# A change to a kernel

A Trainium2 kernel in Tile for eight cores. Each change is traced through the code before it is run; then its result is given, and at the end why.

## The inputs

From the reference program:

~~~python
kernel_name = 'mk_seq_postln_d1_jaxref_r8_30e129'
~~~

The reference program's inputs, by name, type and shape, before any split over the cores:

~~~text
L0_attn_x: bfloat16 [16, 512, 128]
L0_attn_w_qkv: bfloat16 [128, 384]
L0_attn_b_qkv: bfloat16 [384]
L0_attn_w_proj: bfloat16 [128, 128]
L0_attn_b_proj: bfloat16 [128]
L0_ffn_attn_nw: bfloat16 [128]
L0_ffn_attn_nb: bfloat16 [128]
L0_ffn_wg: bfloat16 [128, 8]
L0_ffn_inter_w: bfloat16 [8, 128, 512]
L0_ffn_inter_b: bfloat16 [8, 512]
L0_ffn_output_w: bfloat16 [8, 512, 128]
L0_ffn_output_b: bfloat16 [8, 128]
L0_ffn_res_inter_w: bfloat16 [128, 512]
L0_ffn_res_inter_b: bfloat16 [512]
L0_ffn_res_output_w: bfloat16 [512, 128]
L0_ffn_res_output_b: bfloat16 [128]
L0_ffn_res_coef: bfloat16 [128, 2]
~~~

## The kernel

This version passes the check below.

~~~python
import math
from contextlib import ExitStack, nullcontext
import concourse.tile as tile
from concourse import bass, mybir
from concourse.libnrt import (
    PhysicalAddress,
    get_dma_mask_from_physical,
    logical_to_physical_core_id,
)
F32 = mybir.dt.float32
BF = mybir.dt.bfloat16
F16 = mybir.dt.float16
I32 = mybir.dt.int32
ALU = mybir.AluOpType
AF = mybir.ActivationFunctionType
AX = mybir.AxisListType
NE = 8
NB = 15
ND = NB - NE
SL = NB * 64
CAP = 1024
ISQ = 128.0 ** -0.5
GROUP = [list(range(8))]
def input_shard_spec():
    cores = ("core_a", "core_b", "hbm")
    return {"L0_attn_x": (cores, None, None), "L0_ffn_inter_w": (cores, None, None),
            "L0_ffn_inter_b": (cores, None), "L0_ffn_output_w": (cores, None, None)}
def kernel(tc, ins, outs):
    nc = tc.nc
    V, S, G, PE, SP = nc.vector, nc.scalar, nc.gpsimd, nc.tensor, nc.sync
    out = outs[0]
    x = ins["L0_attn_x"]
    pid = nc.vector.partition_id()
    with ExitStack() as es:
        cp = es.enter_context(tc.tile_pool(name="const", bufs=1))
        wp = es.enter_context(tc.tile_pool(name="work", bufs=2))
        pp = es.enter_context(tc.psum_pool(name="ps", bufs=4))
        def ct(shape, dt, name):
            return cp.tile(shape, dt, name=name)
        def wt(shape, dt, name, bufs=None):
            return wp.tile(shape, dt, name=name)
        def ps(b, shape=(128, 512), dt=F32):
            return pp.tile(list(shape), dt, name=f"ps{b}", bufs=2 if b == "x" else 3)
        cnt_mine = ct([16, NE], F32, "cnt_mine")
        cnt_all = ct([16, 8, NE], F32, "cnt_all")
        recv = ct([128, 8, 2, 512], BF, "recv")
        xb = [ct([128, 4, 128], BF, f"xb{b}") for b in range(2)]
        SP.dma_start(out=xb[0][:], in_=x[0].rearrange("(p j) d -> p j d", j=4))
        wqkv = ct([128, 384], BF, "wqkv")
        S.dma_start(out=wqkv[:], in_=ins["L0_attn_w_qkv"][:, :])
        wpj = ct([128, 128], BF, "wpj")
        S.dma_start(out=wpj[:], in_=ins["L0_attn_w_proj"][:, :])
        bcol = ct([128, 3], BF, "bcol")
        SP.dma_start(out=bcol[:], in_=ins["L0_attn_b_qkv"].rearrange("(c p) -> p c", p=128))
        bprow = ct([1, 128], BF, "bprow")
        S.dma_start(out=bprow[:], in_=ins["L0_attn_b_proj"].rearrange("(o d) -> o d", o=1))
        SP.dma_start(out=xb[1][:], in_=x[1].rearrange("(p j) d -> p j d", j=4))
        ncol = ct([128, 2], BF, "ncol")
        SP.dma_start(out=ncol[:, 0:1], in_=ins["L0_ffn_attn_nw"].rearrange("(p o) -> p o", o=1))
        SP.dma_start(out=ncol[:, 1:2], in_=ins["L0_ffn_attn_nb"].rearrange("(p o) -> p o", o=1))
        w1r = ct([128, 512], BF, "w1r")
        SP.dma_start(out=w1r[:], in_=ins["L0_ffn_inter_w"][0])
        b1 = ct([1, 512], BF, "b1")
        SP.dma_start(out=b1[:], in_=ins["L0_ffn_inter_b"][:, :])
        Wm = ct([128, 1024], BF, "Wm")
        S.dma_start(out=Wm[:, 512:1024].rearrange("p (c m) -> p c m", c=4),
                    in_=ins["L0_ffn_output_w"][0].rearrange("(c p) m -> p c m", p=128))
        W = ct([128, NE, 1024], BF, "W")
        Wf = W[:].rearrange("p e i -> p (e i)")
        wgc = ct([128, 10], BF, "wgc")
        SP.dma_start(out=wgc[:, 0:8], in_=ins["L0_ffn_wg"][:, :])
        SP.dma_start(out=wgc[:, 8:10], in_=ins["L0_ffn_res_coef"][:, :])
        rb1 = ct([1, 512], BF, "rb1")
        SP.dma_start(out=rb1[:], in_=ins["L0_ffn_res_inter_b"].rearrange("(o d) -> o d", o=1))
        rw1r = ct([128, 512], BF, "rw1r")
        SP.dma_start(out=rw1r[:], in_=ins["L0_ffn_res_inter_w"][:, :])
        onesbf = ct([128, 128], BF, "onesbf")
        V.memset(onesbf[:], 1.0)
        identbf = ct([128, 128], BF, "identbf")
        G.affine_select(out=identbf[:], in_=onesbf[:], pattern=[[1, 128]], compare_op=ALU.is_equal,
                        fill=0.0, base=0, channel_multiplier=-1)
        ident32 = ct([128, 128], F32, "ident32")
        V.tensor_copy(ident32[:], identbf[:])
        ident16 = ct([128, 128], F16, "ident16")
        V.tensor_copy(ident16[:], identbf[:])
        ones32 = ct([16, 128], F32, "ones32")
        V.memset(ones32[:], 1.0 / 16.0)
        epsc = ct([128, 3], F32, "epsc")
        V.memset(epsc[:, 0:1], 1e-5)
        V.memset(epsc[:, 1:2], 1e-17)
        V.memset(epsc[:, 2:3], -math.log(2.0))
        avg32 = ct([128, 128], F32, "avg32")
        V.memset(avg32[:], 1.0 / 128.0)
        m64 = ct([128, NE], F32, "m64")
        V.memset(m64[:], -64.0)
        erank = ct([128, NE], F32, "erank")
        G.iota(erank[:], pattern=[[-1, NE]], base=NE, channel_multiplier=0, allow_small_or_imprecise_dtypes=True)
        lstrict = ct([128, 128], BF, "lstrict")
        G.affine_select(out=lstrict[:], in_=onesbf[:], pattern=[[1, 128]], compare_op=ALU.is_gt,
                        fill=0.0, base=0, channel_multiplier=-1)
        lincl = ct([128, 128], BF, "lincl")
        G.affine_select(out=lincl[:], in_=onesbf[:], pattern=[[1, 128]], compare_op=ALU.is_ge,
                        fill=0.0, base=0, channel_multiplier=-1)
        def late_setup():
            with tc.issue_after(state[0]["wgf"].ins):
                G.dma_start(out=rw2[:], in_=ins["L0_ffn_res_output_w"].rearrange("(c p) m -> p c m", p=128))
                G.iota(e64[:], pattern=[[64, NE]], base=0, channel_multiplier=0, allow_small_or_imprecise_dtypes=True)
                G.iota(kend[:], pattern=[[64, ND], [-64, NE]], base=448 - 64, channel_multiplier=0,
                       allow_small_or_imprecise_dtypes=True)
                G.iota(pidx[:], pattern=[[0, 1]], base=0, channel_multiplier=1, allow_small_or_imprecise_dtypes=True)
                G.iota(iota_s[:], pattern=[[1, SL]], base=0, channel_multiplier=0, allow_small_or_imprecise_dtypes=True)
                G.iota(sidx[:], pattern=[[128, 8]], base=0, channel_multiplier=1, allow_small_or_imprecise_dtypes=True)
                G.dma_start(out=rb2[:], in_=ins["L0_ffn_res_output_b"].rearrange("(o d) -> o d", o=1))
                G.dma_start(out=b2[0:8, :], in_=ins["L0_ffn_output_b"][:, :])
                for b in range(2):
                    state[b]["eoT1"] = wt([128, 512], BF, "eoT1")
                    G.memset(state[b]["eoT1"][:, 448:512], 0.0)
                G.memset(mhalf[:], -0.5)
                G.memset(phalf[:], 0.5)
                G.memset(rtab[:, 0:8], 1.0)
                G.memset(rtab[:, 8:16], 0.0)
        rw1 = ct([128, 512], BF, "rw1")
        rw2 = ct([128, 4, 128], BF, "rw2")
        rb2 = ct([1, 128], BF, "rb2")
        rb2b = ct([128, 128], F32, "rb2b")
        b2 = ct([128, 128], BF, "b2")
        V.memset(b2[:], 0.0)
        iota_s = ct([128, SL], F16, "iota_s")
        sidx = ct([128, 8], F32, "sidx")
        kend = ct([128, ND, NE], F32, "kend")
        e64 = ct([128, NE], F32, "e64")
        pidx = ct([128, 1], F32, "pidx")
        mhalf = ct([128, 8], F32, "mhalf")
        phalf = ct([128, 8], F32, "phalf")
        rtab = ct([16, 16], F32, "rtab")
        ncf = ct([128, 2], F32, "ncf")
        nw, nb = ncf[:, 0:1], ncf[:, 1:2]
        dcol = ct([128, 1], F32, "dcol")
        fa = ct([128, 128], BF, "fa")
        avgbf = ct([1, 128], BF, "avgbf")
        V.memset(avgbf[:], 1.0 / 128)
        mv_all = ct([128, 2, 4, 2], F32, "mv_all")
        L_all = ct([128, 2, 4, 10], F32, "L_all")
        m8_all = ct([128, 2, 4], F32, "m8_all")
        wgf = ct([128, 10], F32, "wgf")
        wgn = ct([128, 10], F32, "wgn")
        lb = ct([128, 10], F32, "lb")
        S.preload_act_table_set("natural_log_exp_and_others")
        wT = ct([128, 3, 128], BF, "wT")
        p0 = ps("x", (128, 3, 128), BF)
        for i in range(3):
            PE.transpose(p0[:, i], wqkv[:, i * 128:(i + 1) * 128], identbf[:])
        V.tensor_copy(wT[:], p0[:])
        p1 = ps("x", (128, 512))
        PE.matmul(p1[:, 0:128], lhsT=wT[:, 0], rhs=wT[:, 1], start=True, stop=True)
        PE.matmul(p1[:, 128:256], lhsT=wT[:, 2], rhs=wpj[:], start=True, stop=True)
        mq16 = ct([128, 128], F16, "mq16")
        wvp16 = ct([128, 128], F16, "wvp16")
        cb = ct([128, 1], F32, "cb")
        cvb = ct([128, 128], F32, "cvb")
        V.tensor_copy(mq16[:], p1[:, 0:128])
        S.copy(wvp16[:], p1[:, 128:256])
        p2 = ps("x", (128, 512))
        PE.matmul(p2[:, 256:257], lhsT=wT[:, 1], rhs=bcol[:, 0:1], start=True, stop=True)
        V.tensor_copy(cb[:], p2[:, 256:257])
        PE.matmul(p2[:, 384:512], lhsT=bcol[:, 2:3].to_broadcast([128, 128]), rhs=wpj[:], start=True, stop=False)
        PE.matmul(p2[:, 384:512], lhsT=onesbf[0:1, :], rhs=bprow[:], start=False, stop=True)
        V.tensor_copy(cvb[:], p2[:, 384:512])
        state = [dict(), dict()]
        order = dict(prev=None, cur=None)
        def section(after=None):
            order["prev"] = after or order["cur"]
        def mm(*args, **kw):
            with tc.issue_after(order["prev"].ins) if order["prev"] else nullcontext():
                order["cur"] = PE.matmul(*args, **kw)
            return order["cur"]
        def tr(*args, **kw):
            with tc.issue_after(order["prev"].ins) if order["prev"] else nullcontext():
                order["cur"] = PE.transpose(*args, **kw)
            return order["cur"]
        def scores(b):
            st = state[b]
            xT = wt([128, 512], F16, "xT")
            pt = ps(b, (128, 512), BF)
            for j in range(4):
                PE.transpose(pt[:, j * 128:(j + 1) * 128], xb[b][:, j], identbf[:])
            V.tensor_copy(xT[:], pt[:])
            g16 = wt([128, 512], F16, "g16")
            pg = ps(b)
            PE.matmul(pg[:], lhsT=mq16[:], rhs=xT[:], start=True, stop=True)
            S.activation(g16[:], pg[:], AF.Identity, bias=cb[:])
            v16 = wt([128, 4, 129], F16, "v16")
            V.memset(v16[:, :, 128:129], 1.0)
            nmax = wt([128, 4], BF, "nmax")
            for q in range(4):
                if q == 3 and b == 0:
                    project_v(0, xT, v16, st["pq"][2])
                pq = ps(b)
                with tc.issue_after(state[0]["pq"][2].ins) if b else nullcontext():
                    st.setdefault("pq", []).append(
                        PE.matmul(pq[:], lhsT=g16[:, q * 128:(q + 1) * 128], rhs=xT[:], start=True, stop=True))
                with tc.issue_after(state[0]["last_max"].ins) if b else nullcontext():
                    st["last_max"] = V.tensor_reduce(nmax[:, q:q + 1], pq[:], axis=AX.X, op=ALU.max, negate=True)
            st.update(xT=xT, g16=g16, v16=v16, nmax=nmax)
        def project_v(b, xT, v16, after):
            pv = ps("x", (128, 4, 128))
            with tc.issue_after(after.ins):
                for k in range(4):
                    PE.matmul(pv[:, k], lhsT=xT[:, k * 128:(k + 1) * 128], rhs=wvp16[:], start=True, stop=True)
            S.copy(v16[:, :, 0:128], pv[:])
        def softmax(b):
            st = state[b]
            xT, g16, v16, nmax = st["xT"], st["g16"], st["v16"], st["nmax"]
            pT = wt([128, 4, 512], F16, "pT")
            for k in range(4):
                pk = ps(b)
                h = k - 2
                with tc.issue_after(state[0]["yT_t"][h].ins if b else state[1]["pq"][3].ins) if h + b > 0 and h >= 0 else nullcontext():
                    PE.matmul(pk[:], lhsT=xT[:, k * 128:(k + 1) * 128], rhs=g16[:], start=True, stop=False)
                for q in range(4):
                    st["last_pk"] = PE.matmul(pk[:, q * 128:(q + 1) * 128], lhsT=nmax[:, q:q + 1].to_broadcast([128, 128]),
                                              rhs=identbf[:], start=False, stop=(q == 3))
                with tc.issue_after(state[0]["rr_exp"].ins) if b and h >= 0 else nullcontext():
                    st["last_exp"] = S.activation(pT[:, k], pk[:], AF.Exp, scale=ISQ)
            st["pT"] = pT
        def values(b):
            st = state[b]
            pT, v16, xcv = st["pT"], st["v16"], st["xcv_t"]
            y = wt([128, 4, 128], F32, "y")
            rs = wt([128, 4], F32, "rs")
            bst = wt([128, 4, 6], F32, "bst")
            mv = mv_all[:, b]
            for h in range(2):
                pa = ps(b, (128, 2, 256))
                for i in range(2):
                    j = 2 * h + i
                    for k in range(4):
                        with tc.issue_after(state[0]["yT_t"][1].ins) if b else nullcontext():
                            PE.matmul(pa[:, i, 0:129], lhsT=pT[:, k, j * 128:(j + 1) * 128], rhs=v16[:, k],
                                      start=(k == 0), stop=(k == 3))
                V.reciprocal(rs[:, 2 * h:2 * h + 2], pa[:, :, 128])
                for i in range(2):
                    j = 2 * h + i
                    V.scalar_tensor_tensor(y[:, j], pa[:, i, 0:128], rs[:, j:j + 1], xcv[:, j],
                                           op0=ALU.mult, op1=ALU.add)
                    V.bn_stats(bst[:, j], y[:, j])
                    st["last_aggr"] = V.bn_aggr(mv[:, j], bst[:, j])
            st.update(y=y, mv=mv)
        def logits(b):
            st = state[b]
            y, mv = st["y"], st["mv"]
            lv = wt([128, 4], F32, "lv")
            rr = wt([128, 4], F32, "rr")
            if b == 0:
                S.activation(lv[:], mv[:, :, 1], AF.Ln, bias=epsc[:, 1:2])
                st["rr_exp"] = S.activation(rr[:], lv[:], AF.Exp, scale=-0.5)
            else:
                G.tensor_scalar(lv[:], mv[:, :, 1], 1e-17, None, op0=ALU.add)
                G.tensor_tensor(rr[:], lv[:], mhalf[:, 0:4], op=ALU.pow)
            yT = wt([128, 512], F32, "yT")
            st["yT_t"], st["yT_copy"] = [], []
            for h in range(2):
                py = ps(b, (128, 2, 128))
                for i in range(2):
                    t = PE.transpose(py[:, i], y[:, 2 * h + i], ident32[:])
                st["yT_t"].append(t)
                st["yT_copy"].append(S.copy(yT[:, h * 256:(h + 1) * 256], py[:].rearrange("p j t -> p (j t)")))
            pl = ps(b, (128, 4, 10))
            for j in range(4):
                with tc.issue_after(order["cur"].ins) if b else nullcontext():
                    PE.matmul(pl[:, j], lhsT=yT[:, j * 128:(j + 1) * 128], rhs=wgn[:], start=True, stop=True)
            st.update(rr=rr, pl=pl)
        def standardize(b):
            st = state[b]
            mv, y, rr = st["mv"], st["y"], st["rr"]
            nm1 = wt([128, 4], F32, "nm1")
            G.tensor_tensor(nm1[:], mv[:, :, 0], rr[:], op=ALU.mult)
            G.tensor_scalar(nm1[:], nm1[:], -1.0, 1.0, op0=ALU.mult, op1=ALU.add)
            z16 = wt([128, 4, 128], BF, "z16")
            for j in (0, 1) if b == 0 else ():
                with tc.issue_after(state[1]["last_exp"].ins):
                    S.activation(z16[:, j], y[:, j], AF.Identity, bias=nm1[:, j:j + 1], scale=rr[:, j:j + 1])
            for j in (2, 3) if b == 0 else range(4):
                st["z16_last"] = G.tensor_scalar(z16[:, j], y[:, j], rr[:, j:j + 1], nm1[:, j:j + 1], op0=ALU.mult, op1=ALU.add)
            st["z16"] = z16
        def transpose_z(b):
            st = state[b]
            pz = ps(b, (128, 512), BF)
            for j in range(4):
                PE.transpose(pz[:, j * 128:(j + 1) * 128], st["z16"][:, j], identbf[:])
            aT16 = wt([128, 512], BF, "aT16")
            S.copy(aT16[:], pz[:])
            st["aT16"] = aT16
        def fold_n():
            G.tensor_copy(ncf[:], ncol[:])
            G.tensor_tensor(dcol[:], nb, nw, op=ALU.subtract)
            G.tensor_scalar(dcol[:], dcol[:], 1.0 / 128, None, op0=ALU.mult)
            fa_ = G.tensor_scalar(fa[:], identbf[:], nw, dcol[:], op0=ALU.mult, op1=ALU.add)
            with tc.issue_after(fa_.ins):
                for b in range(2):
                    state[b]["xcv_t"] = wt([128, 4, 128], F32, "xcv")
                    state[b]["xcv"] = G.tensor_tensor(state[b]["xcv_t"][:], xb[b][:],
                                                      cvb[:].unsqueeze(1).to_broadcast([128, 4, 128]), op=ALU.add)
            with tc.issue_after(state[1]["xcv"].ins):
                state[0]["wgf"] = G.tensor_scalar(wgf[:], wgc[:], nw, None, op0=ALU.mult)
        def fold_g():
            pw = ps("x", (128, 2, 10))
            with tc.issue_after(state[0]["last_pk"].ins):
                PE.matmul(pw[:, 0], lhsT=avg32[:], rhs=wgf[:], start=True, stop=True)
                PE.matmul(pw[:, 1], lhsT=ncol[:, 1:2].to_broadcast([128, 128]), rhs=wgc[:], start=True, stop=True)
            with tc.issue_after(state[0]["last_max"].ins):
                V.tensor_tensor(wgn[:], wgf[:], pw[:, 0], op=ALU.subtract)
                V.tensor_copy(lb[:], pw[:, 1])
        def fold_w(dst, w, b, after, after2=None):
            pf = ps("x")
            with tc.issue_after(after.ins):
                PE.matmul(pf[:], lhsT=fa[:], rhs=w, start=True, stop=False)
                PE.matmul(pf[:], lhsT=avgbf[:], rhs=b, start=False, stop=True)
            with tc.issue_after(after2.ins) if after2 else nullcontext():
                S.copy(dst, pf[:])
        def routing(b):
            st = state[b]
            L = L_all[:, b]
            V.tensor_tensor(L, st["pl"][:], st["rr"][:].unsqueeze(2).to_broadcast([128, 4, 10]), op=ALU.mult)
            V.tensor_tensor(L, L, lb[:].unsqueeze(1).to_broadcast([128, 4, 10]), op=ALU.add)
            L8 = L[:, :, 0:8]
            m8 = m8_all[:, b]
            V.tensor_reduce(m8, L8, axis=AX.X, op=ALU.max)
            m8b = m8.unsqueeze(2).to_broadcast([128, 4, 8])
            er = erank[:].unsqueeze(1).to_broadcast([128, 4, 8])
            t1 = wt([128, 4, 8], F32, "t1")
            V.tensor_tensor(t1[:], L8, m8b, op=ALU.is_equal)
            V.tensor_tensor(t1[:], t1[:], er, op=ALU.mult)
            ix = wt([128, 4], F32, "ix")
            V.tensor_reduce(ix[:], t1[:], axis=AX.X, op=ALU.max)
            mask = wt([128, 4, 8], BF, "mask")
            V.tensor_tensor(mask[:], er, ix[:].unsqueeze(2).to_broadcast([128, 4, 8]), op=ALU.is_equal)
            pc = ps(b, (128, 5, 8))
            if b:
                section(state[0]["l1"][2])
            for ji in range(4):
                (mm if b else PE.matmul)(pc[:, 4], lhsT=onesbf[:], rhs=mask[:, ji], start=(ji == 0), stop=(ji == 3))
            for jo in range(4):
                for ji in range(4):
                    (mm if b else PE.matmul)(pc[:, jo], lhsT=(lincl if ji < jo else lstrict)[:], rhs=mask[:, ji],
                              start=(ji == 0), stop=(ji == 3))
            loc = pc[:, 0:4]
            em = wt([128, 4], F32, "em")
            V.tensor_scalar(em[:], ix[:], -64.0, 512.0, op0=ALU.mult, op1=ALU.add)
            pad = wt([128, NE], I32, "pad")
            V.tensor_scalar(pad[:], pc[:, 4], -1.0, 63.0, op0=ALU.add, op1=ALU.max)
            V.tensor_scalar(pad[:], pad[:], -64, None, op0=ALU.bitwise_and)
            dd = wt([128, NE + 1], F32, "dd")
            V.memset(dd[:, 0:1], 448.0)
            V.tensor_tensor_scan(dd[:, 1:NE + 1], m64[:], pad[:], 448.0, op0=ALU.add, op1=ALU.add)
            bc = lambda t: t.unsqueeze(1).to_broadcast([128, 4, 8])
            t3 = wt([128, 4, 8], F32, "t3")
            V.tensor_tensor(t3[:], mask[:], loc, op=ALU.mult)
            rank = wt([128, 4], F32, "rank")
            V.tensor_reduce(rank[:], t3[:], axis=AX.X, op=ALU.add)
            t2 = wt([128, 4, 8], F32, "t2")
            V.tensor_tensor(t2[:], mask[:], bc(dd[:, 0:NE]), op=ALU.mult)
            dm = wt([128, 4], F32, "dm")
            V.tensor_reduce(dm[:], t2[:], axis=AX.X, op=ALU.add)
            V.tensor_tensor(em[:], em[:], rank[:], op=ALU.add)
            pos = wt([128, 4], F32, "pos")
            V.scalar_tensor_tensor(pos[:], rank[:], 64.0, dm[:], op0=ALU.is_ge, op1=ALU.mult)
            V.tensor_tensor(pos[:], pos[:], em[:], op=ALU.add)
            pos16 = wt([128, 4], F16, "pos16")
            V.tensor_copy(pos16[:], pos[:])
            cmp = wt([128, ND, NE], F32, "cmp")
            V.tensor_tensor(cmp[:], kend[:], dd[:, 1:NE + 1].unsqueeze(1).to_broadcast([128, ND, NE]), op=ALU.is_ge)
            ebs = wt([128, ND], F32, "ebs")
            V.tensor_reduce(ebs[:], cmp[:], axis=AX.X, op=ALU.add)
            ebi = wt([1, 8], I32, "ebi")
            V.tensor_scalar(ebi[:, 0:ND], ebs[0:1, :], 7.0, None, op0=ALU.min)
            wov = wt([128, ND, 1024], BF, "wov")
            for k in range(ND):
                q = G if b and k < 3 else SP
                reg = q.value_load(ebi[0:1, k:k + 1], min_val=0, max_val=7)
                q.dma_start(out=wov[:, k], in_=Wf[:, bass.ds(reg * 1024, 1024)])
            pb = ps(b)
            for j in range(4):
                PE.matmul(pb[:, j * 128:(j + 1) * 128], lhsT=pos16[:, j:j + 1].to_broadcast([128, 128]),
                          rhs=ident16[:], start=True, stop=True)
            posb = wt([128, 512], F16, "posb")
            S.copy(posb[:], pb[:])
            e1 = wt([128, NB], BF, "e1")
            G.tensor_copy(e1[:, 0:8], identbf[:, 0:8])
            G.tensor_scalar(e1[:, 8:NB], ebs[:], 7.0, pidx[:], op0=ALU.min, op1=ALU.is_equal)
            cnt = wt([128, NE], F32, "cnt")
            S.copy(cnt[:], pc[:, 4])
            st.update(mask=mask, cnt=cnt, rank=rank, wov=wov, e1=e1, posb=posb, pos=pos, P=wt([128, 4, SL], BF, "P"))
        def build_p(b, g):
            st = state[b]
            lo, hi = ((0, 512), (512, SL))[g]
            for j in range(4):
                with tc.issue_after(state[1]["last_aggr"].ins) if g else nullcontext():
                    st["last_P"] = V.tensor_scalar(st["P"][:, j, lo:hi], iota_s[:, lo:hi], st["pos"][:, j:j + 1], None,
                                                   op0=ALU.is_equal)
        def gate():
            L = L_all[:].rearrange("p b j e -> p (b j) e")
            mv = mv_all[:].rearrange("p b j t -> p (b j) t")
            m8 = m8_all[:].rearrange("p b j -> p (b j)")
            lv = ct([128, 8], F32, "lv8")
            sd = ct([128, 8], F32, "sd")
            with tc.issue_after(state[1]["z16_last"].ins):
                G.tensor_scalar(lv[:], mv[:, :, 1], 0.25, 0.25e-5, op0=ALU.mult, op1=ALU.add)
                G.tensor_tensor(sd[:], lv[:], phalf[:], op=ALU.pow)
            ef = ct([128, 8], F32, "ef")
            with tc.issue_after(state[1]["z16_last"].ins):
                G.tensor_scalar(ef[:], mv[:, :, 1], 1e-5 / 4, 1e-10 / 4, op0=ALU.mult, op1=ALU.add)
            sub = ct([128, 8, 10], F32, "sub")
            G.tensor_tensor(sub[:, :, 0:8], L[:, :, 0:8], m8.unsqueeze(2).to_broadcast([128, 8, 8]), op=ALU.subtract)
            m2 = ct([128, 8], F32, "m2")
            den = ct([128, 8, 10], F32, "den")
            gs = ct([128, 2, 8], F32, "gs")
            with tc.issue_after(state[1]["last_P"].ins):
                V.tensor_tensor(m2[:], L[:, :, 8], L[:, :, 9], op=ALU.max)
                V.tensor_tensor(sub[:, :, 8:10], L[:, :, 8:10], m2[:].unsqueeze(2).to_broadcast([128, 8, 2]),
                                op=ALU.subtract)
                with tc.issue_after(state[1]["gelu_set"].ins):
                    S.activation(sub[:], sub[:], AF.Tanh, scale=0.5)
                V.tensor_scalar(den[:], sub[:], -1.0, 1.0, op0=ALU.mult, op1=ALU.add)
                V.reciprocal(den[:], den[:])
                V.scalar_tensor_tensor(sub[:], sub[:], 1.0, den[:], op0=ALU.add, op1=ALU.mult)
                V.tensor_reduce(gs[:, 0], sub[:, :, 0:8], axis=AX.X, op=ALU.add)
                V.tensor_reduce(gs[:, 1], sub[:, :, 8:10], axis=AX.X, op=ALU.add)
                V.reciprocal(gs[:], gs[:])
            g1 = ct([128, 2, 8], F32, "g1")
            G.tensor_tensor(g1[:], gs[:], sd[:].unsqueeze(1).to_broadcast([128, 2, 8]), op=ALU.mult)
            c0 = ct([128, 8], F32, "c0")
            G.tensor_tensor(c0[:], sub[:, :, 8], g1[:, 1], op=ALU.mult)
            c1 = ct([128, 8], F32, "c1")
            G.tensor_tensor(c1[:], sub[:, :, 9], g1[:, 1], op=ALU.mult)
            state[1]["pool_last"] = G.tensor_tensor(c1[:], c1[:], gs[:, 0], op=ALU.mult)
            for b in range(2):
                state[b].update(c0=c0[:, 4 * b:4 * b + 4], c1=c1[:, 4 * b:4 * b + 4], ef=ef[:, 4 * b:4 * b + 4])
        def build_c(b):
            st = state[b]
            C = wt([128, 8, 512], BF, "C")
            for s in range(8):
                with tc.issue_after(state[1]["last_P"].ins):
                    V.tensor_scalar(C[:, s], st["posb"][:], sidx[:, s:s + 1], None, op0=ALU.is_equal)
            st["C"] = C
        def gather(b, g):
            section()
            st = state[b]
            if g == 0:
                st["xdT"] = wt([128, SL], BF, "xdT")
            lo, hi = ((0, 512), (512, SL))[g]
            xdT, P = st["xdT"], st["P"]
            px = ps(b)
            for j in range(4):
                mm(px[:, 0:hi - lo], lhsT=st["z16"][:, j], rhs=P[:, j, lo:hi], start=(j == 0), stop=(j == 3))
            if b == 0:
                S.copy(xdT[:, lo:hi], px[:, 0:hi - lo])
            else:
                V.tensor_copy(xdT[:, lo:hi], px[:, 0:hi - lo])
        def expert_bias(b):
            section()
            st = state[b]
            pb2 = ps("x", (128, NB))
            mm(pb2[:], lhsT=b2[:], rhs=st["e1"][:], start=True, stop=True)
            st["b2e"] = wt([128, NB], F32, "b2e")
            S.copy(st["b2e"][:], pb2[:])
        def layer1(b, g):
            section()
            st = state[b]
            k0, k1 = (0, NE) if g == 0 else (NE, NB)
            wsrc = W if g == 0 else st["wov"]
            hT = wt([128, 4, 512], BF, f"hT{g}")
            st["hT", g] = hT
            n = k1 - k0
            for c in range(4):
                ph = ps(b)
                for i in range(n):
                    last = mm(ph[:, i * 64:(i + 1) * 64], lhsT=wsrc[:, i, c * 128:(c + 1) * 128],
                              rhs=st["xdT"][:, (k0 + i) * 64:(k0 + i + 1) * 64], start=True, stop=True)
                st.setdefault("l1", []).append(last)
                with tc.issue_after(state[1]["gelu_set"].ins):
                    st["last_gelu"] = S.activation(hT[:, c, 0:n * 64], ph[:, 0:n * 64], AF.Gelu_apprx_tanh)
        def layer2(b, g):
            section()
            st = state[b]
            hT = st["hT", g]
            k0, k1 = (0, NE) if g == 0 else (NE, NB)
            n = k1 - k0
            wsrc = W if g == 0 else st["wov"]
            po = ps(b, (128, n, 64))
            for i in range(n):
                for c in range(4):
                    mm(po[:, i], lhsT=wsrc[:, i, 512 + c * 128:640 + c * 128],
                       rhs=hT[:, c, i * 64:(i + 1) * 64], start=(c == 0), stop=(c == 3))
            if g == 0:
                eoT = wt([128, 512], BF, "eoT0")
            else:
                eoT = st["eoT1"]
            st["eoT", g] = eoT
            V.tensor_tensor(eoT[:, 0:n * 64].rearrange("p (k s) -> p k s", s=64), po[:],
                            st["b2e"][:, k0:k1].unsqueeze(2).to_broadcast([128, n, 64]), op=ALU.add)
        def untranspose(b, g):
            section()
            st = state[b]
            eo = wt([128, 4, 128], BF, f"eo{g}")
            st["eo", g] = eo
            pe = ps(b, (128, 4, 128), BF)
            for s in range(4):
                tr(pe[:, s], st["eoT", g][:, s * 128:(s + 1) * 128], identbf[:])
            V.tensor_copy(eo[:], pe[:])
        def resmlp_in(b, cs=range(4)):
            st = state[b]
            if b:
                section()
            if cs[0] == 0:
                st["hr"] = wt([128, 4, 512], BF, "hr")
            hr = st["hr"]
            for c in cs:
                ph = ps("x")
                (mm if b else PE.matmul)(ph[:], lhsT=rw1[:, c * 128:(c + 1) * 128], rhs=st["aT16"][:], start=True, stop=True)
                with tc.issue_after(state[1]["gelu_set"].ins):
                    S.activation(hr[:, c], ph[:], AF.Gelu_apprx_tanh)
        def resmlp_out(b):
            st = state[b]
            hr = st["hr"]
            section()
            pr = ps("x", (128, 4, 128))
            for j in range(4):
                for c in range(4):
                    mm(pr[:, j], lhsT=hr[:, c, j * 128:(j + 1) * 128], rhs=rw2[:, c], start=(c == 0), stop=(c == 3))
            st["pr"] = pr
        def residual(b):
            st = state[b]
            pr = st["pr"]
            t = wt([128, 4, 128], F32, "tmix")
            yc = wt([128, 4, 128], F32, "yc")
            G.tensor_tensor(yc[:], rb2b[:].unsqueeze(1).to_broadcast([128, 4, 128]),
                            st["c0"].unsqueeze(2).to_broadcast([128, 4, 128]), op=ALU.mult)
            G.tensor_tensor(yc[:], yc[:], st["y"][:], op=ALU.add)
            for j in range(4):
                S.activation(t[:, j], pr[:, j], AF.Identity, scale=st["c0"][:, j:j + 1])
                G.tensor_tensor(t[:, j], t[:, j], yc[:, j], op=ALU.add)
            st["t"] = t
        def combine_mm(b, g):
            section()
            st = state[b]
            if g == 0:
                st["pm"] = [ps(0, (128, 2, 128)) for h in range(2)]
            for j in range(4):
                for s in range(4 * g, 4 * g + 4):
                    mm(st["pm"][j // 2][:, j % 2], lhsT=st["C"][:, s, j * 128:(j + 1) * 128], rhs=st["eo", g][:, s % 4],
                       start=(s == 0 and j % 2 == 0), stop=(s == 7 and j % 2 == 1))
        def combine(b, off):
            st = state[b]
            mask, pm = st["mask"], st["pm"]
            t6 = wt([128, 4, 8], F32, "t6")
            V.tensor_tensor(t6[:], mask[:], off.unsqueeze(1).to_broadcast([128, 4, 8]), op=ALU.mult)
            gl = wt([128, 4], F32, "gl")
            V.tensor_reduce(gl[:], t6[:], axis=AX.X, op=ALU.add)
            V.tensor_tensor(gl[:], gl[:], st["rank"][:], op=ALU.add)
            cm = wt([128, 4], F32, "cm")
            V.scalar_tensor_tensor(cm[:], gl[:], float(CAP), st["c1"], op0=ALU.is_lt, op1=ALU.mult)
            o = wt([128, 4, 128], F32, "o")
            bst = wt([128, 4, 6], F32, "bst2")
            mv = wt([128, 4, 2], F32, "mv2")
            rr = wt([128, 4], F32, "rr2")
            vv = wt([128, 4], F32, "vv2")
            o16 = recv[:, 0, b].rearrange("p (j d) -> p j d", j=4)
            nm = wt([128, 4], F32, "nm2")
            for j0, j1 in ((0, 2), (2, 4)):
                hs = slice(j0, j1)
                for j in range(j0, j1):
                    V.scalar_tensor_tensor(o[:, j], pm[j // 2][:, j % 2], cm[:, j:j + 1], st["t"][:, j],
                                           op0=ALU.mult, op1=ALU.add)
                    V.bn_stats(bst[:, j], o[:, j])
                    V.bn_aggr(mv[:, j], bst[:, j])
                V.tensor_tensor(vv[:, hs], mv[:, hs, 1], st["ef"][:, hs], op=ALU.add)
                if b == 0:
                    G.tensor_tensor(rr[:, hs], vv[:, hs], mhalf[:, 0:2], op=ALU.pow)
                else:
                    if j0 == 0:
                        with tc.issue_after(st["last_gelu"].ins):
                            ln_set = S.preload_act_table_set("natural_log_exp_and_others")
                    with tc.issue_after(ln_set.ins):
                        S.activation(vv[:, hs], vv[:, hs], AF.Ln)
                        S.activation(rr[:, hs], vv[:, hs], AF.Exp, scale=-0.5)
                if b == 0:
                    G.tensor_tensor(nm[:, hs], mv[:, hs, 0], rr[:, hs], op=ALU.mult)
                    G.tensor_scalar(nm[:, hs], nm[:, hs], -1.0, None, op0=ALU.mult)
                else:
                    V.scalar_tensor_tensor(nm[:, hs], mv[:, hs, 0], -1.0, rr[:, hs], op0=ALU.mult, op1=ALU.mult)
                for j in range(j0, j1):
                    if j % 2 == 0 or b == 0:
                        S.activation(o16[:, j], o[:, j], AF.Identity, bias=nm[:, j:j + 1], scale=rr[:, j:j + 1])
                    else:
                        V.tensor_scalar(o16[:, j], o[:, j], mv[:, j, 0:1], rr[:, j:j + 1], op0=ALU.subtract, op1=ALU.mult)
        def send(b, j0, j1, i, cc):
            lo, hi = j0 * 128, j1 * 128
            sem = cc.sems[i]
            for arm in tc.SwitchCoreId([mybir.EngineType.Pool, mybir.EngineType.SP], n=128):
                r = arm.logical % 8
                base = arm.logical - r
                if r == 0:
                    srcs = 0
                    for k in range(1, 8):
                        src = logical_to_physical_core_id(base + k, arm.node_id_4)
                        srcs += get_dma_mask_from_physical(src, int(arm) % 128).bit_count()
                    cc.wait_inc(sem, srcs, acquire=[recv[:, 1:8, b, lo:hi]])
                    SP.dma_start(
                        out=out.rearrange("(r b) (p f) d -> b p r (f d)", b=2, p=128)[b][:, :, lo:hi],
                        in_=recv[:, :, b, lo:hi])
                else:
                    dst = logical_to_physical_core_id(base, arm.node_id_4)
                    pa = PhysicalAddress.from_phys(dst, node_id=arm.node_id_4)
                    cc.remote_dma(recv[:, r, b, lo:hi], recv[:, 0, b, lo:hi], remote_sem=sem, pid=pa.pnc,
                                  routing_id=pa.rid, dma_engine_mask=get_dma_mask_from_physical(int(arm) % 128, dst))
        with tc.collective(replica_groups=GROUP, shared_outs=[cnt_all[:], recv[:], W[:]], sems=6) as cc:
            fold_n()
            late_setup()
            scores(0)
            scores(1)
            softmax(0)
            project_v(1, state[1]["xT"], state[1]["v16"], state[0]["last_pk"])
            fold_w(Wm[:, 0:512], w1r[:], b1[:], state[0]["last_pk"])
            inc = cc.remote_dma_broadcast_einops(W[:], Wm[:], remote_sem=cc.sems[1], repeat="R p f -> S p R f")
            cc.wait_inc(cc.sems[1], inc, acquire=[W[:]])
            fold_g()
            fold_w(rw1[:], rw1r[:], rb1[:], state[0]["last_pk"], state[0]["last_exp"])
            values(0)
            logits(0)
            softmax(1)
            standardize(0)
            transpose_z(0)
            routing(0)
            values(1)
            build_p(0, 0)
            gather(0, 0)
            prb = ps("x", (128, 128))
            PE.matmul(prb[:], lhsT=onesbf[0:1, :], rhs=rb2[:], start=True, stop=True)
            S.copy(rb2b[:], prb[:])
            with tc.issue_after(state[1]["last_exp"].ins), tc.issue_after(state[0]["rr_exp"].ins), \
                    tc.issue_after(state[0]["yT_copy"][1].ins):
                state[1]["gelu_set"] = S.preload_act_table_set("gelu_apprx_tanh_and_others")
            logits(1)
            resmlp_in(0)
            expert_bias(0)
            layer1(0, 0)
            standardize(1)
            transpose_z(1)
            build_p(0, 1)
            routing(1)
            build_p(1, 0)
            build_p(1, 1)
            V.tensor_tensor(cnt_mine[:], state[0]["cnt"][0:16, :], state[1]["cnt"][0:16, :], op=ALU.add)
            inc = cc.remote_dma_broadcast_einops(cnt_all[:], cnt_mine[:], remote_sem=cc.sems[0], repeat="R p f -> S p R f")
            cc.wait_inc(cc.sems[0], inc, acquire=[cnt_all[:]])
            layer2(0, 0)
            gather(0, 1)
            resmlp_in(1, (0, 1))
            gather(1, 0)
            untranspose(0, 0)
            layer1(0, 1)
            gate()
            resmlp_in(1, (2, 3))
            layer1(1, 0)
            expert_bias(1)
            layer2(0, 1)
            resmlp_out(0)
            residual(0)
            gather(1, 1)
            build_c(0)
            sel = wt([16, 8, NE], F32, "sel")
            V.tensor_tensor(sel[:], cnt_all[:], rtab[:, bass.ds(8 - pid, 8)].unsqueeze(2).to_broadcast([16, 8, NE]), op=ALU.mult)
            pre = wt([16, NE], F32, "pre")
            V.tensor_reduce(pre[:], sel[:].rearrange("p r e -> p e r"), axis=AX.X, op=ALU.add)
            pf = ps("x", (128, NE))
            PE.matmul(pf[:], lhsT=ones32[:], rhs=pre[:], start=True, stop=True)
            off0 = wt([128, NE], F32, "off0")
            V.tensor_copy(off0[:], pf[:])
            off1 = wt([128, NE], F32, "off1")
            V.tensor_tensor(off1[:], off0[:], state[0]["cnt"][:], op=ALU.add)
            untranspose(0, 1)
            layer1(1, 1)
            combine_mm(0, 0)
            combine_mm(0, 1)
            layer2(1, 0)
            combine(0, off0[:])
            resmlp_out(1)
            residual(1)
            layer2(1, 1)
            untranspose(1, 0)
            untranspose(1, 1)
            build_c(1)
            send(0, 0, 2, 2, cc)
            send(0, 2, 4, 3, cc)
            combine_mm(1, 0)
            combine_mm(1, 1)
            combine(1, off1[:])
            send(1, 0, 2, 4, cc)
            send(1, 2, 4, 5, cc)
~~~

## The check

Each version is built for the chip and then run in the instruction-level simulator with its race detector on. The run must end, and the outputs must be finite and agree with the reference within bounds. A version can fail by a data race, a semaphore race, a deadlock, NaN or inf, wrong values, a read of memory that it has not written, or a refusal by the build. The simulator fills memory that was never written with NaN and refuses most reads of bytes that still belong to an earlier tile. Tile gives a tile its slot at its first write; tiles of one tag take their slots in the order in which the code first writes them, while other ready work may be reordered; a deadlock over slots is found when the kernel is built. The race detector takes semaphore waits and drains, with what follows from them, as order. Queue order serves between TensorE's matmuls and transposes, except in the row-tile case below; on another engine it does not order a compute instruction's write after an earlier compute instruction's read, whatever the distance. It also counts as data races, when nothing orders them, two engines on one PSUM bank and 32-partition quadrant, reads included; two matmuls from different row tiles of one tiling mode into one bank and quadrant; and two Pool instructions in which different Q7 cores both read or both write the same 16 partitions, the cores being counted from each operand's start partition. A wait on an engine's compute instruction covers its earlier compute instructions. Most reads of SBUF or PSUM bytes last written under another tensor's name are refused, padding included.

## Change 1, to the kernel above

~~~diff
--- before.py
+++ after.py
@@ -287,7 +287,8 @@
             st = state[b]
             pz = ps(b, (128, 512), BF)
             for j in range(4):
-                PE.transpose(pz[:, j * 128:(j + 1) * 128], st["z16"][:, j], identbf[:])
+                with tc.issue_after(state[0]["l1"][2].ins) if b else nullcontext():
+                    PE.transpose(pz[:, j * 128:(j + 1) * 128], st["z16"][:, j], identbf[:])
             aT16 = wt([128, 512], BF, "aT16")
             S.copy(aT16[:], pz[:])
             st["aT16"] = aT16
@@ -398,50 +399,52 @@
                 with tc.issue_after(state[1]["last_aggr"].ins) if g else nullcontext():
                     st["last_P"] = V.tensor_scalar(st["P"][:, j, lo:hi], iota_s[:, lo:hi], st["pos"][:, j:j + 1], None,
                                                    op0=ALU.is_equal)
-        def gate():
+        def gate_in():
             L = L_all[:].rearrange("p b j e -> p (b j) e")
             mv = mv_all[:].rearrange("p b j t -> p (b j) t")
             m8 = m8_all[:].rearrange("p b j -> p (b j)")
-            lv = ct([128, 8], F32, "lv8")
-            sd = ct([128, 8], F32, "sd")
+            sub = ct([128, 8, 9], F32, "sub")
             with tc.issue_after(state[1]["z16_last"].ins):
+                G.tensor_tensor(sub[:, :, 0:8], L[:, :, 0:8], m8.unsqueeze(2).to_broadcast([128, 8, 8]), op=ALU.subtract)
+                G.tensor_tensor(sub[:, :, 8], L[:, :, 8], L[:, :, 9], op=ALU.subtract)
+                th = ct([128, 8, 9], F32, "th")
+                with tc.issue_after(state[1]["gelu_set"].ins):
+                    S.activation(th[:], sub[:], AF.Tanh, scale=0.5)
+                lv = ct([128, 8], F32, "lv8")
+                sd = ct([128, 8], F32, "sd")
                 G.tensor_scalar(lv[:], mv[:, :, 1], 0.25, 0.25e-5, op0=ALU.mult, op1=ALU.add)
                 G.tensor_tensor(sd[:], lv[:], phalf[:], op=ALU.pow)
-            ef = ct([128, 8], F32, "ef")
-            with tc.issue_after(state[1]["z16_last"].ins):
+                ef = ct([128, 8], F32, "ef")
                 G.tensor_scalar(ef[:], mv[:, :, 1], 1e-5 / 4, 1e-10 / 4, op0=ALU.mult, op1=ALU.add)
-            sub = ct([128, 8, 10], F32, "sub")
-            G.tensor_tensor(sub[:, :, 0:8], L[:, :, 0:8], m8.unsqueeze(2).to_broadcast([128, 8, 8]), op=ALU.subtract)
-            m2 = ct([128, 8], F32, "m2")
-            den = ct([128, 8, 10], F32, "den")
-            gs = ct([128, 2, 8], F32, "gs")
+                c0 = ct([128, 8], F32, "c0")
+                G.tensor_scalar(c0[:], th[:, :, 8], 0.5, 0.5, op0=ALU.mult, op1=ALU.add)
+                G.tensor_tensor(c0[:], c0[:], sd[:], op=ALU.mult)
+                c1 = ct([128, 8], F32, "c1")
+                G.tensor_scalar(c1[:], th[:, :, 8], -0.5, 0.5, op0=ALU.mult, op1=ALU.add)
+                G.tensor_tensor(c1[:], c1[:], sd[:], op=ALU.mult)
+            for b in range(2):
+                state[b].update(c0=c0[:, 4 * b:4 * b + 4], ef=ef[:, 4 * b:4 * b + 4])
+            return th, c1
+        def gate_out(th, c1):
+            t8 = th[:, :, 0:8]
+            den = ct([128, 8, 8], F32, "den")
+            gs = ct([128, 8], F32, "gs")
+            c1g = ct([128, 8], F32, "c1g")
             with tc.issue_after(state[1]["last_P"].ins):
-                V.tensor_tensor(m2[:], L[:, :, 8], L[:, :, 9], op=ALU.max)
-                V.tensor_tensor(sub[:, :, 8:10], L[:, :, 8:10], m2[:].unsqueeze(2).to_broadcast([128, 8, 2]),
-                                op=ALU.subtract)
-                with tc.issue_after(state[1]["gelu_set"].ins):
-                    S.activation(sub[:], sub[:], AF.Tanh, scale=0.5)
-                V.tensor_scalar(den[:], sub[:], -1.0, 1.0, op0=ALU.mult, op1=ALU.add)
+                V.tensor_scalar(den[:], t8, -1.0, 1.0, op0=ALU.mult, op1=ALU.add)
                 V.reciprocal(den[:], den[:])
-                V.scalar_tensor_tensor(sub[:], sub[:], 1.0, den[:], op0=ALU.add, op1=ALU.mult)
-                V.tensor_reduce(gs[:, 0], sub[:, :, 0:8], axis=AX.X, op=ALU.add)
-                V.tensor_reduce(gs[:, 1], sub[:, :, 8:10], axis=AX.X, op=ALU.add)
+                V.scalar_tensor_tensor(den[:], t8, 1.0, den[:], op0=ALU.add, op1=ALU.mult)
+                V.tensor_reduce(gs[:], den[:], axis=AX.X, op=ALU.add)
                 V.reciprocal(gs[:], gs[:])
-            g1 = ct([128, 2, 8], F32, "g1")
-            G.tensor_tensor(g1[:], gs[:], sd[:].unsqueeze(1).to_broadcast([128, 2, 8]), op=ALU.mult)
-            c0 = ct([128, 8], F32, "c0")
-            G.tensor_tensor(c0[:], sub[:, :, 8], g1[:, 1], op=ALU.mult)
-            c1 = ct([128, 8], F32, "c1")
-            G.tensor_tensor(c1[:], sub[:, :, 9], g1[:, 1], op=ALU.mult)
-            state[1]["pool_last"] = G.tensor_tensor(c1[:], c1[:], gs[:, 0], op=ALU.mult)
+                V.tensor_tensor(c1g[:], c1[:], gs[:], op=ALU.mult)
             for b in range(2):
-                state[b].update(c0=c0[:, 4 * b:4 * b + 4], c1=c1[:, 4 * b:4 * b + 4], ef=ef[:, 4 * b:4 * b + 4])
+                state[b]["c1"] = c1g[:, 4 * b:4 * b + 4]
         def build_c(b):
             st = state[b]
             C = wt([128, 8, 512], BF, "C")
             for s in range(8):
                 with tc.issue_after(state[1]["last_P"].ins):
-                    V.tensor_scalar(C[:, s], st["posb"][:], sidx[:, s:s + 1], None, op0=ALU.is_equal)
+                    (G if s == 7 else V).tensor_scalar(C[:, s], st["posb"][:], sidx[:, s:s + 1], None, op0=ALU.is_equal)
             st["C"] = C
         def gather(b, g):
             section()
@@ -507,7 +510,10 @@
             pe = ps(b, (128, 4, 128), BF)
             for s in range(4):
                 tr(pe[:, s], st["eoT", g][:, s * 128:(s + 1) * 128], identbf[:])
-            V.tensor_copy(eo[:], pe[:])
+            if b == 1 and g == 0:
+                S.copy(eo[:], pe[:])
+            else:
+                V.tensor_copy(eo[:], pe[:])
         def resmlp_in(b, cs=range(4)):
             st = state[b]
             if b:
@@ -520,6 +526,13 @@
                 (mm if b else PE.matmul)(ph[:], lhsT=rw1[:, c * 128:(c + 1) * 128], rhs=st["aT16"][:], start=True, stop=True)
                 with tc.issue_after(state[1]["gelu_set"].ins):
                     S.activation(hr[:, c], ph[:], AF.Gelu_apprx_tanh)
+        def residual_in(b):
+            st = state[b]
+            yc = wt([128, 4, 128], F32, "yc")
+            G.tensor_tensor(yc[:], rb2b[:].unsqueeze(1).to_broadcast([128, 4, 128]),
+                            st["c0"].unsqueeze(2).to_broadcast([128, 4, 128]), op=ALU.mult)
+            G.tensor_tensor(yc[:], yc[:], st["y"][:], op=ALU.add)
+            st["yc"] = yc
         def resmlp_out(b):
             st = state[b]
             hr = st["hr"]
@@ -533,10 +546,7 @@
             st = state[b]
             pr = st["pr"]
             t = wt([128, 4, 128], F32, "tmix")
-            yc = wt([128, 4, 128], F32, "yc")
-            G.tensor_tensor(yc[:], rb2b[:].unsqueeze(1).to_broadcast([128, 4, 128]),
-                            st["c0"].unsqueeze(2).to_broadcast([128, 4, 128]), op=ALU.mult)
-            G.tensor_tensor(yc[:], yc[:], st["y"][:], op=ALU.add)
+            yc = st["yc"]
             for j in range(4):
                 S.activation(t[:, j], pr[:, j], AF.Identity, scale=st["c0"][:, j:j + 1])
                 G.tensor_tensor(t[:, j], t[:, j], yc[:, j], op=ALU.add)
@@ -648,6 +658,7 @@
             standardize(1)
             transpose_z(1)
             build_p(0, 1)
+            th, c1 = gate_in()
             routing(1)
             build_p(1, 0)
             build_p(1, 1)
@@ -655,14 +666,16 @@
             inc = cc.remote_dma_broadcast_einops(cnt_all[:], cnt_mine[:], remote_sem=cc.sems[0], repeat="R p f -> S p R f")
             cc.wait_inc(cc.sems[0], inc, acquire=[cnt_all[:]])
             layer2(0, 0)
+            residual_in(0)
             gather(0, 1)
             resmlp_in(1, (0, 1))
             gather(1, 0)
             untranspose(0, 0)
             layer1(0, 1)
-            gate()
+            gate_out(th, c1)
             resmlp_in(1, (2, 3))
             layer1(1, 0)
+            residual_in(1)
             expert_bias(1)
             layer2(0, 1)
             resmlp_out(0)
~~~

### Trace

1. The hunks in order.
 - `transpose_z`: for b=1 the four `PE.transpose` into `pz` (tag ps1) get an edge from `state[0]["l1"][2]`.
 - `gate()` is split. `gate_in` holds the subtractions, Tanh, `sd`, `ef`, `c0` and an ungated `c1`; `sub` shrinks to [128,8,9] and `th` is new. `gate_out` holds the 8-way sum, with `den` [128,8,8], `gs` [128,8] and new `c1g`. `pool_last` goes.
 - `build_c`: slice s=7 moves to `G`.
 - `untranspose`: the (1,0) copy moves to `S.copy`.
 - `residual_in` is new and takes the `yc` work; `residual` reads `st["yc"]`.
 - The call list: `gate_in()` stands between `build_p(0, 1)` and `routing(1)`; `residual_in(0)` follows `layer2(0, 0)`; `gate_out` stands where `gate()` stood; `residual_in(1)` follows `layer1(1, 0)`.

2. The edge in `transpose_z`. Does the named instruction exist when the edge is made? `layer1(0, 0)` runs before `transpose_z(1)` and appends four entries to `l1`, so index 2 is the last matmul of c=2. For b=0, `transpose_z(0)` comes earlier but takes `nullcontext()`, since the conditional is evaluated first. Could the edge close a cycle? `l1[2]` needs `W`, `xdT` and ps0 slots; none depends on `pz` of batch 1 or on `aT16` of batch 1. Tag ps1 is written in the order `py`, `py`, `pl`, `pz`, then `pc` in `routing(1)`. With 3 slots, `pz` takes the slot of the first of those to be released, and `py` is released by `S.copy` into `yT`. The `pc` matmuls already stand behind `section(state[0]["l1"][2])`. No loop is found.

3. The legality of the operands in `gate_in`. `G.tensor_tensor` on `sub`, `L`, `m8` and `th` touches SBUF only, so the rule that GpSimd has no PSUM access is respected. `S.activation(th[:], sub[:], AF.Tanh, scale=0.5)` reads and writes SBUF float32. The slice `sub[:, :, 8]` is in range for a last dimension of 9.

4. The arithmetic. With t = tanh((a-b)/2), the two-way softmax is 0.5+0.5t and 0.5-0.5t. `c0` is that times `sd`, and `c1` likewise. The old code formed (1+t)/(1-t), which is exp(x), and normalised it; for two entries this gives the same value. The 8-way part keeps that form: `den` = 1-t, its reciprocal, (1+t) times it, the sum, the reciprocal. `V.tensor_tensor(c1g[:], c1[:], gs[:], op=ALU.mult)` matches the old `c1*gs[:,0]`. The algebra holds if the inputs are right.

5. Who writes the inputs of `gate_in`? `mv_all[:, 0]` comes from `values(0)` and `mv_all[:, 1]` from `values(1)`; both calls precede. `phalf` is set in `late_setup`. `L_all` and `m8_all` are written only in `routing(b)`: `L = L_all[:, b]` followed by `V.tensor_tensor(L, st["pl"][:], ...)`, and `V.tensor_reduce(m8, L8, ...)` with `m8 = m8_all[:, b]`. `routing(0)` has run and fills `L_all[:, 0]` and `m8_all[:, 0]`.

6. Question: have `L_all[:, 1]` and `m8_all[:, 1]` been written when `gate_in` reads? The read is `L_all[:].rearrange("p b j e -> p (b j) e")`, used as `L[:, :, 0:8]` over all 8 (b j) rows. Rows 0 to 3 are b=0 and rows 4 to 7 are b=1. The call list is `build_p(0, 1)`, `th, c1 = gate_in()`, `routing(1)`. So rows 4 to 7 are read by an instruction traced before their first writer.

7. Could reordering save it? Dependencies are tracked through tile access history. A read traced before a write makes the later `V.tensor_tensor(L, ...)` of `routing(1)` wait for the Pool read, which is the opposite of the needed direction. The edge on `gate_in` is `state[1]["z16_last"]`, from `standardize(1)`, and says nothing about `routing(1)`. Nothing named in `gate_in` waits for `routing(1)`; `gelu_set` depends on `last_exp`, `rr_exp` and `yT_copy`.

8. Could the bytes have been written some other way? `L_all` and `m8_all` are `ct` tiles of the const pool with `bufs=1`, each with a name of its own. No memset of either is printed. Each gets its slot at the first write, in `routing(0)`, and the b=1 half stays unwritten: 4×10 float32 per partition of `L_all` and 4 of `m8_all`. The simulator holds NaN in such bytes. The first subtraction, `sub[:, :, 0:8]`, therefore reads 32 unwritten `L` elements and 4 unwritten `m8` elements per partition. The second reads columns 8 and 9 of the same rows.

9. The consequence onward. `th` rows 4 to 7 become NaN, then `c0[:, 4:8]` and `c1[:, 4:8]`. `residual_in(1)` multiplies by `c0`, and `combine(1, ...)` uses `c1`. Batch 1's output would be NaN if the run went on. Batch 0 uses only rows 0 to 3 and is sound.

10. Order of `routing(1)` after it: its V write of `L_all[:, 1]` follows the Pool reads under an order that Tile makes, so this is no race, only a stale direction.

11. The remaining places. `build_c` s=7 on `G` reads `posb` (F16) and `sidx` in SBUF and writes BF; `G.tensor_scalar` with a per-partition scalar and `is_equal` is the form already used for `e1`. V slices and the G slice write disjoint columns of `C`. `S.copy(eo[:], pe[:])` reads PSUM bf16, which ScalarE may do, and writes SBUF.

12. `residual_in(0)` reads `c0`, `y` and `rb2b`; `S.copy(rb2b[:], prb[:])` precedes. The `yc` tag has 2 slots and 2 writers, so no wait for a slot arises. `residual(b)` runs after each `residual_in(b)`. `pool_last` has no other printed user. `gate_out` waits on `last_P`, set by the earlier `build_p(1, 1)`, and sets `c1` before `combine(0, ...)`.

13. Weighing. One fault is found and it holds on every schedule: the moved `gate_in` reads the batch 1 half of `L_all` and `m8_all` before `routing(1)` writes it. It is met at the first Pool subtraction, before any NaN reaches an output. It may also be reported as NaN, since the fill is NaN, but the event itself is a read of memory that was never written. The forecast is that failure.

Verdict before the run: it reads memory that it has not written, or goes out of bounds (chance of passing: 3 in 100).

### Result

The version read memory that it had not written, or went out of bounds.

~~~text
concourse.bass_interp.WorkerFailure: Worker process crashed during simulation: 2 (exit code 1), 5 (exit code 1), 6 (exit code 1), 8 (exit code 1)
Worker 2 raised RuntimeError: Attempt to read data for sbuf tensor L_all_181 (id: 52) accessed memory that's partially uninitialized
(The other workers' errors are in this exception's `raised`, and on stderr.)
~~~

## Trying a fix

Steps 6 to 8 found this fault. The message's `L_all_181` is `L_all`: `routing(0)` has written its batch 0 half, hence "partially uninitialized", and the two subtractions in `gate_in` read the batch 1 half. `m8_all` has the same gap, so one move past `routing(1)` covers both.

~~~diff
--- before.py
+++ after.py
@@ -659,6 +659,6 @@
             transpose_z(1)
             build_p(0, 1)
+            routing(1)
             th, c1 = gate_in()
-            routing(1)
             build_p(1, 0)
             build_p(1, 1)
~~~

Both halves of `L_all` and `m8_all` now have their writers traced before the Pool subtractions, so Tile makes those reads wait. `gate_in` still precedes `residual_in(0)`, `residual_in(1)` and `gate_out`. The patch adds no tile. The remaining risk is a second fault in the change that the crash hid, such as the `transpose_z` edge or the Pool slice of `C`; operands and slots show none, so a pass is likely. Chance of passing: 90 in 100.

The patched version passed the check.

The pass confirms that the read before its producer was the fault and that no second failure lay behind it; the patched version was not run on a chip. The patch cures the fault. It gives up the place of `gate_in` ahead of the Pool work of `routing(1)` in the call list. The `lv`, `sd` and `ef` instructions read nothing that `routing(1)` writes, so they could have stayed in front. No run tested the other hunks singly.

## Why change 1 failed

Tile builds its dependencies from the access history: a read waits for the writes traced before it, and a write traced later can only be held behind that read. Before the change `gate()` was called after `routing(1)`, which put both batches' writers in front of the reads. A chip would be harmed: the code puts the read ahead of its producer, so batch 1's gates would come from whatever the SBUF held.

The trace in hindsight. The forecast was right, and steps 6 to 8 decided it. Step 3 misnames one instruction: `gate_in` reads `th` with `G.tensor_scalar`, not `G.tensor_tensor`; the operands are in SBUF all the same. The result settles that the read itself is refused before any NaN reaches an output, as step 13 expected. The view in steps 2 and 12 that the slots cause no deadlock holds for the patched version, which keeps those lines. Batch 1's NaN path in step 9 was not run.

To carry over. When a block is split and its first half moved earlier, list each tile it reads and check that every slice, here both batches of `L_all` and `m8_all`, has its writer traced before the new call.
